# A change to a kernel

A Trainium2 kernel in raw Bass. Each change is traced through the code before it is run; then its result is given, and at the end why.

## The inputs

From the reference program:

~~~python
kernel_name = 'mk_rec_standalone_d1_rec_r8_6b3016'
~~~

The reference program's inputs, by name, type and shape:

~~~text
r_x: float32 [512, 40, 64]
L0_rec_Wq0: float32 [128, 64]
L0_rec_Wk0: float32 [128, 64]
L0_rec_Wv0: float32 [128, 64]
L0_rec_Wr0: float32 [128, 64]
L0_rec_lnw0: float32 [128]
L0_rec_lnb0: float32 [128]
L0_rec_Wq1: float32 [128, 128]
L0_rec_Wk1: float32 [128, 128]
L0_rec_Wv1: float32 [128, 128]
L0_rec_Wr1: float32 [128, 128]
L0_rec_lnw1: float32 [128]
L0_rec_lnb1: float32 [128]
L0_rec_Wq2: float32 [128, 128]
L0_rec_Wk2: float32 [128, 128]
L0_rec_Wv2: float32 [128, 128]
L0_rec_Wr2: float32 [128, 128]
L0_rec_lnw2: float32 [128]
L0_rec_lnb2: float32 [128]
L0_rec_Wf: float32 [1, 5120]
L0_rec_bf: float32 [1]
~~~

## The kernel

This version passes the check below.

~~~python
import concourse.bass as bass
from concourse import mybir
from contextlib import ExitStack
B, F, E0, D, H, HD, LAYERS = 512, 40, 64, 128, 2, 64, 3
SPT = 3
P = SPT * F
TILES = 4
SPG = SPT * TILES
TOK = TILES * P
STREAMS = 3
BODY = STREAMS * LAYERS
PASSES = -(-B // (SPG * STREAMS))
UNITS = PASSES * BODY
LAST_START = B - SPG
FULL = B // SPG
GROUPS = PASSES * STREAMS
TH = TILES * H
QW = P
QPAD = P - F
EPS = 1e-5
SCALE = 1.0 / HD ** 0.5
def build(nc, x, wq, wk, wv, wr, lnw, lnb, wf, bf, out):
    f32 = mybir.dt.float32
    ALU = mybir.AluOpType
    ACT = mybir.ActivationFunctionType
    AX = mybir.AxisListType
    ctx = ExitStack()
    with ctx:
        def sb(name, shape, dt=f32):
            return ctx.enter_context(nc.sbuf_tensor(name, shape, dt))
        def pb(name):
            return ctx.enter_context(nc.psum_tensor(name, [128, 512], f32))
        def sem(name):
            return ctx.enter_context(nc.semaphore(name))
        ident = sb("ident", [128, 128])
        in_sample = sb("in_sample", [P, SPT])
        ones = sb("ones", [128, 128])
        minus_half = sb("minus_half", [P, TILES])
        w_raw = sb("w_raw", [D, LAYERS, 4, D])
        w_t = sb("w_t", [D, LAYERS, 4, D])
        ln_w = sb("ln_w", [D, LAYERS])
        ln_b = sb("ln_b", [D, LAYERS])
        wf_rows = sb("wf_rows", [P, D])
        lnw_rows = sb("lnw_rows", [P, D])
        wf_scaled = sb("wf_scaled", [P, D])
        lnb_rows = sb("lnb_rows", [F, D])
        wfb = sb("wfb", [F, D])
        wfb_sum = sb("wfb_sum", [F, 1])
        bf_col = sb("bf_col", [128, 1])
        head_bias = sb("head_bias", [128, 1])
        x_in = sb("x_in", [P, STREAMS, TILES, E0])
        xt = sb("xt", [D, STREAMS, TOK])
        q_pad = sb("q_pad", [D, QPAD + SPG * QW])
        k_diag = sb("k_diag", [D, SPG, H, F])
        v_sb = sb("v_sb", [P, STREAMS, TILES * D])
        smax = sb("smax", [P, TH])
        shifted = sb("shifted", [P, TH, F])
        expd = sb("expd", [P, TH, F])
        ssum = sb("ssum", [P, TH])
        rsum = sb("rsum", [P, TH])
        rsum_own = sb("rsum_own", [P, TH, SPT])
        probs = sb("probs", [P, TH, SPT, F])
        probs_t = sb("probs_t", [P, TH, P])
        o_sb = sb("o_sb", [P, TILES, D])
        stats = sb("stats", [P, TILES, 6])
        mean_var = sb("mean_var", [P, TILES, 2])
        neg_mean = sb("neg_mean", [P, TILES])
        var_eps = sb("var_eps", [P, TILES])
        rstd = sb("rstd", [P, TILES])
        normed = sb("normed", [P, TILES, D])
        weighed = sb("weighed", [P, TILES, D])
        z = sb("z", [P, GROUPS * TILES])
        ZH = GROUPS * TILES // 2
        e_y = sb("e_y", [ZH, 2, SPT])
        d_y = sb("d_y", [ZH, 2, SPT])
        y = sb("y", [ZH, 2, SPT])
        q_ps, k_ps, v_ps, s_ps, pta_ps, ptb_ps, o_ps, xt_ps = (
            pb(n) for n in ("q_ps", "k_ps", "v_ps", "s_ps", "pta_ps", "ptb_ps", "o_ps", "xt_ps"))
        pt_ps = (pta_ps, ptb_ps)
        weights_in = sem("weights_in")
        small_in = sem("small_in")
        masks_zeroed = sem("masks_zeroed")
        masks_built = sem("masks_built")
        pads_zeroed = sem("pads_zeroed")
        wt_ready = sem("wt_ready")
        wt_copied = sem("wt_copied")
        wf_step = sem("wf_step")
        head_bias_ready = sem("head_bias_ready")
        head_bias_copied = sem("head_bias_copied")
        x_loaded = [sem(f"x_loaded{s}") for s in range(STREAMS)]
        xt_ready = sem("xt_ready")
        xt_copied = sem("xt_copied")
        q_ready = sem("q_ready")
        k_ready = sem("k_ready")
        v_ready = sem("v_ready")
        q_copied = sem("q_copied")
        k_copied = sem("k_copied")
        v_copied = sem("v_copied")
        scores_ready = sem("scores_ready")
        max_done = sem("max_done")
        shift_done = sem("shift_done")
        exp_done = sem("exp_done")
        sum_done = sem("sum_done")
        rsum_done = sem("rsum_done")
        rsum_own_done = sem("rsum_own_done")
        probs_done = [sem("probs_a_done"), sem("probs_b_done")]
        pt_ready = [sem("pta_ready"), sem("ptb_ready")]
        pt_copied = [sem("pta_copied"), sem("ptb_copied")]
        o_ready = sem("o_ready")
        relu_done = sem("relu_done")
        stats_done = sem("stats_done")
        mean_var_done = sem("mean_var_done")
        neg_mean_done = sem("neg_mean_done")
        var_eps_done = sem("var_eps_done")
        rstd_done = sem("rstd_done")
        normed_done = sem("normed_done")
        weighed_done = sem("weighed_done")
        z_done = sem("z_done")
        logits_ready = sem("logits_ready")
        head_step = sem("head_step")
        y_exp = sem("y_exp")
        y_ready = sem("y_ready")
        y_written = sem("y_written")
        waits_apart = {e.engine: sem(f"waits_apart_{n}")
                       for n, e in (("pool", nc.gpsimd), ("dve", nc.vector), ("pe", nc.tensor))}
        block = ctx.enter_context(nc.Block())
        def over_units(engine, slot, last):
            for j in range(BODY):
                slot(0, j)
            with engine.Fori(1, PASSES) as i:
                for j in range(BODY):
                    slot(i, j)
            last()
        def unit(i, j):
            return i * BODY + j
        def layer(j):
            return (j % BODY) // STREAMS
        def wait_apart(engine, semaphore, count):
            engine.wait_ge(semaphore, count)
            if not isinstance(count, int):
                engine.sem_inc(waits_apart[engine.engine], 1)
        def before(i, j, by=1):
            return (i, j - by) if j >= by else (i - 1, j - by + BODY)
        def exists(i, j, by=1):
            return not (isinstance(i, int) and i == 0 and j < by)
        def normalise(engine, half):
            own = slice(half * TILES, (half + 1) * TILES)
            engine.tensor_tensor(probs[:, own, :, :],
                                 expd[:, own, :].rearrange("p a (s f) -> p a s f", s=1).to_broadcast([P, TILES, SPT, F]),
                                 rsum_own[:, own, :].rearrange("p a (s f) -> p a s f", f=1).to_broadcast([P, TILES, SPT, F]),
                                 ALU.mult).then_inc(probs_done[half], 1)
        @block.sync
        def _(sp):
            for s in range(STREAMS):
                sp.dma_start(x_in[:, s, :, :], x[s * SPG:(s + 1) * SPG].rearrange("(t s) f e -> (s f) t e", t=TILES))\
                    .then_inc(x_loaded[s], 16)
            for l in range(LAYERS):
                for n, w in enumerate((wq, wk, wv, wr)):
                    sp.dma_start(w_raw[:, l, n, 0:w[l].shape[1]], w[l]).then_inc(weights_in, 16)
            with sp.Fori(1, FULL // STREAMS) as i:
                for s in range(STREAMS):
                    sp.wait_ge(xt_ready, unit(i, s) - BODY + 1)
                    sp.dma_start(x_in[:, s, :, :],
                                 x[bass.ds(i * (STREAMS * SPG) + s * SPG, SPG)].rearrange("(t s) f e -> (s f) t e", t=TILES))\
                        .then_inc(x_loaded[s], 16)
            for i in range(FULL // STREAMS, PASSES + 1):
                for s in range(STREAMS if i < PASSES else 1):
                    sp.wait_ge(xt_ready, unit(i, s) - BODY + 1)
                    sp.dma_start(x_in[:, s, :, :], x[LAST_START:B].rearrange("(t s) f e -> (s f) t e", t=TILES))\
                        .then_inc(x_loaded[s], 16)
            sp.wait_ge(y_ready, 1)
            full_rows = FULL * TILES
            done = 0
            for r0, r1, at in ((0, ZH, 0), (ZH, full_rows, ZH * SPT), (full_rows, full_rows + TILES, LAST_START)):
                half = r0 // ZH
                sp.dma_start(out[at:at + (r1 - r0) * SPT, 0].rearrange("(r s) -> r s", s=SPT),
                             y[r0 - half * ZH:r1 - half * ZH, half, :]).then_inc(y_written, 16)
                done += 16
                sp.wait_ge(y_written, done)
        @block.gpsimd
        def _(pool):
            for m in (ident, in_sample):
                pool.memset(m[:], 0.0 if m is ident else 1.0).then_inc(masks_zeroed, 1)
            pool.memset(ones[:], 1.0).then_inc(masks_built, 1)
            pool.memset(minus_half[:], -0.5).then_inc(masks_built, 1)
            pool.wait_ge(masks_zeroed, 2)
            pool.affine_select(out=ident[:], in_=ident[:], compare_op=ALU.not_equal, fill=1.0, base=0,
                               pattern=[[-1, 128]], channel_multiplier=1).then_inc(masks_built, 1)
            pool.affine_select(out=in_sample[:], in_=in_sample[:], compare_op=ALU.is_ge, fill=0.0, base=0,
                               pattern=[[-F, SPT]], channel_multiplier=1).then_inc(masks_zeroed, 1)
            pool.wait_ge(masks_zeroed, 3)
            pool.affine_select(out=in_sample[:], in_=in_sample[:], compare_op=ALU.is_ge, fill=0.0, base=F - 1,
                               pattern=[[F, SPT]], channel_multiplier=-1).then_inc(masks_built, 1)
            pool.wait_ge(small_in, 16 * (2 * LAYERS + SPT + 3))
            pool.tensor_tensor(wf_scaled[:], wf_rows[:], lnw_rows[:], ALU.mult).then_inc(wf_step, 1)
            pool.tensor_tensor(wfb[:], wf_rows[0:F, :], lnb_rows[:], ALU.mult).then_inc(wf_step, 1)
            pool.wait_ge(wf_step, 2)
            def finish(i, j):
                k = unit(i, j)
                wait_apart(pool, mean_var_done, k + 1)
                pool.tensor_scalar(var_eps[:], mean_var[:, :, 1], EPS, None, ALU.add).then_inc(var_eps_done, 1)
                pool.tensor_scalar(neg_mean[:], mean_var[:, :, 0], -1.0, None, ALU.mult).then_inc(neg_mean_done, 1)
                pool.wait_ge(var_eps_done, k + 1)
                pool.tensor_tensor(rstd[:], var_eps[:], minus_half[:], ALU.pow).then_inc(rstd_done, 1)
                pool.wait_ge(neg_mean_done, k + 1)
                wait_apart(pool, rstd_done, k + 1)
                for t in range(TILES):
                    ins = pool.tensor_scalar(normed[:, t, :], o_sb[:, t, :], neg_mean[:, t:t + 1],
                                             rstd[:, t:t + 1], ALU.add, ALU.mult)
                ins.then_inc(normed_done, 1)
                if layer(j) == LAYERS - 1:
                    pool.wait_ge(normed_done, k + 1)
                    group = i * STREAMS + j % STREAMS
                    if not (isinstance(group, int) and group == 0):
                        pool.wait_ge(z_done, group)
                    pool.tensor_tensor(weighed[:], normed[:],
                                       wf_scaled[:].rearrange("p (a d) -> p a d", a=1).to_broadcast([P, TILES, D]),
                                       ALU.mult).then_inc(weighed_done, 1)
            def slot(i, j):
                pool.wait_ge(rsum_own_done, unit(i, j) + 1)
                normalise(pool, 1)
                if exists(i, j):
                    finish(*before(i, j))
            over_units(pool, slot, lambda: finish(PASSES - 1, BODY - 1))
        @block.scalar
        def _(act):
            for l in range(LAYERS):
                act.dma_start(ln_w[:, l:l + 1], lnw[l].rearrange("(d a) -> d a", a=1)).then_inc(small_in, 16)
                act.dma_start(ln_b[:, l:l + 1], lnb[l].rearrange("(d a) -> d a", a=1)).then_inc(small_in, 16)
            for s in range(SPT):
                act.dma_start(wf_rows[s * F:(s + 1) * F, :], wf[0].rearrange("(f d) -> f d", d=D)).then_inc(small_in, 16)
            last = LAYERS - 1
            act.dma_start(lnw_rows[:], lnw[last].rearrange("(a d) -> a d", a=1).to_broadcast([P, D])).then_inc(small_in, 16)
            act.dma_start(lnb_rows[:], lnb[last].rearrange("(a d) -> a d", a=1).to_broadcast([F, D])).then_inc(small_in, 16)
            act.dma_start(bf_col[:], bf.rearrange("(a d) -> a d", a=1).to_broadcast([128, 1])).then_inc(small_in, 16)
            act.wait_ge(small_in, 16 * (2 * LAYERS + SPT + 3))
            def copy_xt(to, stream, src_layer):
                act.wait_ge(xt_ready, to + 1)
                if src_layer is None:
                    act.activation(xt[0:E0, stream, :], xt_ps[0:E0, 0:TOK], ACT.Copy).then_inc(xt_copied, 1)
                else:
                    act.activation(xt[:, stream, :], xt_ps[:, 0:TOK], ACT.Identity,
                                   scale=ln_w[:, src_layer:src_layer + 1],
                                   bias=ln_b[:, src_layer:src_layer + 1]).then_inc(xt_copied, 1)
            copy_xt(0, 0, None)
            act.wait_ge(pads_zeroed, 2)
            def slot(i, j):
                k = unit(i, j)
                q_view = q_pad[:, QPAD:].rearrange("p (n w) -> p n w", w=QW)[:, :, 0:F]
                act.wait_ge(q_ready, k + 1)
                act.activation(q_view, q_ps[:, 0:TOK].rearrange("p (n f) -> p n f", f=F), ACT.Copy).then_inc(q_copied, 1)
                act.wait_ge(k_ready, k + 1)
                for h in range(H):
                    ins = act.activation(k_diag[h * HD:(h + 1) * HD, :, h, :],
                                         k_ps[h * HD:(h + 1) * HD, 0:TOK].rearrange("p (n f) -> p n f", f=F), ACT.Copy)
                ins.then_inc(k_copied, 1)
                act.wait_ge(v_ready, k + 1)
                act.activation(v_sb[:, j % STREAMS, :], v_ps[0:P, :], ACT.Copy).then_inc(v_copied, 1)
                if exists(i, j):
                    copy_pt(k - 1)
                src = layer(j - 2)
                copy_xt(k + 1, (j + 1) % STREAMS, None if src == LAYERS - 1 else src)
                act.wait_ge(shift_done, k + 1)
                act.activation(expd[:], shifted[:], ACT.Exp, scale=SCALE).then_inc(exp_done, 1)
                if exists(i, j):
                    relu(k - 1)
            def copy_pt(k):
                act.wait_ge(pt_ready[1], k + 1)
                act.activation(probs_t[:, TILES:, :], pt_ps[1][0:P, 0:TOK].rearrange("p (a f) -> p a f", f=P), ACT.Copy)\
                    .then_inc(pt_copied[1], 1)
            def relu(k):
                act.wait_ge(o_ready, k + 1)
                if not (isinstance(k, int) and k == 0):
                    act.wait_ge(normed_done, k)
                act.activation(o_sb[:].rearrange("p t d -> p (t d)"), o_ps[0:P, :], ACT.Relu).then_inc(relu_done, 1)
            def last():
                copy_pt(UNITS - 1)
                relu(UNITS - 1)
            over_units(act, slot, last)
            act.wait_ge(logits_ready, 1)
            act.activation(e_y[:], s_ps[0:ZH, 0:2 * SPT].rearrange("p (a s) -> p a s", a=2), ACT.Exp,
                           scale=-1.0, bias=head_bias[0:ZH, :]).then_inc(y_exp, 1)
        @block.vector
        def _(dve):
            dve.memset(q_pad[:], 0.0).then_inc(pads_zeroed, 1)
            dve.memset(k_diag[:].rearrange("p n h f -> p (n h f)"), 0.0).then_inc(pads_zeroed, 1)
            dve.wait_ge(masks_built, 4)
            for l in range(LAYERS):
                dve.wait_ge(wt_ready, l + 1)
                rows = E0 if l == 0 else D
                dve.tensor_copy(w_t[0:rows, l, :, :].rearrange("p n d -> p (n d)"), (s_ps, o_ps, q_ps)[l][0:rows, :])\
                    .then_inc(wt_copied, 1)
            dve.wait_ge(wf_step, 2)
            dve.tensor_reduce(wfb_sum[:], wfb[:], AX.X, ALU.add).then_inc(wf_step, 1)
            dve.wait_ge(head_bias_ready, 1)
            dve.tensor_scalar(head_bias[:], k_ps[:, 0:1], bf_col[:, 0:1], -1.0, ALU.add, ALU.mult)\
                .then_inc(head_bias_copied, 1)
            def copy_pt(k):
                dve.wait_ge(pt_ready[0], k + 1)
                dve.tensor_copy(probs_t[:, 0:TILES, :], pt_ps[0][0:P, 0:TOK].rearrange("p (a f) -> p a f", f=P))\
                    .then_inc(pt_copied[0], 1)
            def moments(k):
                dve.wait_ge(relu_done, k + 1)
                for t in range(TILES):
                    ins = dve.bn_stats(stats[:, t, :], o_sb[:, t, :])
                ins.then_inc(stats_done, 1)
                wait_apart(dve, stats_done, k + 1)
                for t in range(TILES):
                    ins = dve.bn_aggr(mean_var[:, t, :], stats[:, t, :])
                ins.then_inc(mean_var_done, 1)
            def read_out(i, j):
                group = i * STREAMS + j % STREAMS
                dve.wait_ge(weighed_done, group + 1)
                dve.tensor_reduce(z[:, bass.ds(group * TILES, TILES)], weighed[:], AX.X, ALU.add).then_inc(z_done, 1)
            def slot(i, j):
                k = unit(i, j)
                if exists(i, j):
                    copy_pt(k - 1)
                dve.wait_ge(scores_ready, k + 1)
                s_view = s_ps[0:P, 0:TH * F].rearrange("p (a f) -> p a f", f=F)
                dve.tensor_reduce(smax[:], s_view, AX.X, ALU.max).then_inc(max_done, 1)
                dve.wait_ge(max_done, k + 1)
                dve.tensor_tensor(shifted[:], s_view,
                                  smax[:].rearrange("p (a b) -> p a b", b=1).to_broadcast([P, TH, F]),
                                  ALU.subtract).then_inc(shift_done, 1)
                dve.wait_ge(exp_done, k + 1)
                dve.tensor_reduce(ssum[:], expd[:], AX.X, ALU.add).then_inc(sum_done, 1)
                dve.wait_ge(sum_done, k + 1)
                dve.reciprocal(rsum[:], ssum[:]).then_inc(rsum_done, 1)
                dve.wait_ge(rsum_done, k + 1)
                dve.tensor_tensor(rsum_own[:],
                                  rsum[:].rearrange("p (a b) -> p a b", b=1).to_broadcast([P, TH, SPT]),
                                  in_sample[:].rearrange("p (a b) -> p a b", a=1).to_broadcast([P, TH, SPT]),
                                  ALU.mult).then_inc(rsum_own_done, 1)
                dve.wait_ge(rsum_own_done, k + 1)
                normalise(dve, 0)
                if exists(i, j):
                    moments(k - 1)
                if exists(i, j, 2) and layer(j - 2) == LAYERS - 1:
                    read_out(*before(i, j, 2))
            def last():
                copy_pt(UNITS - 1)
                moments(UNITS - 1)
                read_out(PASSES - 1, BODY - 2)
                read_out(PASSES - 1, BODY - 1)
            over_units(dve, slot, last)
            dve.wait_ge(y_exp, 1)
            dve.tensor_scalar(d_y[:], e_y[:], 1.0, None, ALU.add).then_inc(head_step, 1)
            dve.wait_ge(head_step, 1)
            dve.reciprocal(y[:], d_y[:]).then_inc(y_ready, 1)
        @block.tensor
        def _(pe):
            pe.wait_ge(masks_built, 4)
            def transpose_x(to, stream, loaded):
                wait_apart(pe, x_loaded[stream], loaded)
                for t in range(TILES):
                    ins = pe.transpose(xt_ps[0:E0, t * P:(t + 1) * P], x_in[:, stream, t, :], ident[0:P, 0:P])
                ins.then_inc(xt_ready, 1)
            transpose_x(0, 0, 16)
            pe.wait_ge(weights_in, 16 * 4 * LAYERS)
            for l in range(LAYERS):
                rows = E0 if l == 0 else D
                for n in range(4):
                    ins = pe.transpose((s_ps, o_ps, q_ps)[l][0:rows, n * D:(n + 1) * D],
                                       w_raw[:, l, n, 0:rows], ident[:])
                ins.then_inc(wt_ready, 1)
            pe.wait_ge(wf_step, 3)
            pe.matmul(k_ps[:, 0:1], ones[0:F, :], wfb_sum[:], start=True, stop=True).then_inc(head_bias_ready, 1)
            pe.wait_ge(wt_copied, LAYERS)
            pe.wait_ge(head_bias_copied, 1)
            def project_qk(k, j):
                rows = E0 if layer(j) == 0 else D
                pe.wait_ge(xt_copied, k + 1)
                pe.matmul(q_ps[:, 0:TOK], w_t[0:rows, layer(j), 0, :], xt[0:rows, j % STREAMS, :], start=True, stop=True)\
                    .then_inc(q_ready, 1)
                pe.matmul(k_ps[:, 0:TOK], w_t[0:rows, layer(j), 1, :], xt[0:rows, j % STREAMS, :], start=True, stop=True)\
                    .then_inc(k_ready, 1)
            def scores(k):
                pe.wait_ge(q_copied, k + 1)
                pe.wait_ge(k_copied, k + 1)
                for t in range(TILES):
                    for s in range(SPT):
                        n = t * SPT + s
                        at = QPAD + n * QW - s * F
                        ins = pe.matmul(s_ps[0:P, t * H * F:(t + 1) * H * F], q_pad[:, at:at + P],
                                        k_diag[:, n, :, :].rearrange("p h f -> p (h f)"),
                                        start=(s == 0), stop=(s == SPT - 1))
                ins.then_inc(scores_ready, 1)
            def project_v(k, j):
                rows = E0 if layer(j) == 0 else D
                if not (isinstance(k, int) and k == 0):
                    pe.wait_ge(v_copied, k)
                for t in range(TILES):
                    ins = pe.matmul(v_ps[0:P, t * D:(t + 1) * D], xt[0:rows, j % STREAMS, t * P:(t + 1) * P],
                                    w_t[0:rows, layer(j), 2, :], start=True, stop=True)
                ins.then_inc(v_ready, 1)
            def project_r(k, j):
                rows = E0 if layer(j) == 0 else D
                if not (isinstance(k, int) and k == 0):
                    pe.wait_ge(relu_done, k)
                for t in range(TILES):
                    pe.matmul(o_ps[0:P, t * D:(t + 1) * D], xt[0:rows, j % STREAMS, t * P:(t + 1) * P],
                              w_t[0:rows, layer(j), 3, :], start=(t == 0), stop=False, skip_group_check=True)
            def transpose_probs(k):
                for half in range(2):
                    pe.wait_ge(probs_done[half], k + 1)
                    for a in range(TILES):
                        src = probs[:, half * TILES + a, :, :].rearrange("p s f -> p (s f)")
                        ins = pe.transpose(pt_ps[half][0:P, a * P:(a + 1) * P], src, ident[0:P, 0:P])
                    ins.then_inc(pt_ready[half], 1)
            def attend(k, j):
                pe.wait_ge(v_copied, k + 1)
                for half in range(2):
                    pe.wait_ge(pt_copied[half], k + 1)
                    for a in range(TILES):
                        th = half * TILES + a
                        ins = pe.matmul(o_ps[0:P, th * HD:(th + 1) * HD], probs_t[:, th, :],
                                        v_sb[:, j % STREAMS, th * HD:(th + 1) * HD], start=False, stop=True, skip_group_check=True)
                ins.then_inc(o_ready, 1)
            def transpose_input(i, j):
                k = unit(i, j)
                if layer(j - 2) == LAYERS - 1:
                    group_pass = i + (1 if j == BODY - 1 else 0)
                    transpose_x(k + 1, (j + 1) % STREAMS, 16 * group_pass + 16)
                else:
                    pe.wait_ge(normed_done, k - 1)
                    for t in range(TILES):
                        ins = pe.transpose(xt_ps[:, t * P:(t + 1) * P], normed[:, t, :], ident[0:P, 0:P])
                    ins.then_inc(xt_ready, 1)
            def slot(i, j):
                k = unit(i, j)
                project_qk(k, j)
                if exists(i, j):
                    project_r(k - 1, j - 1)
                project_v(k, j)
                if exists(i, j):
                    transpose_probs(k - 1)
                scores(k)
                transpose_input(i, j)
                if exists(i, j):
                    attend(k - 1, j - 1)
            def last():
                project_r(UNITS - 1, BODY - 1)
                transpose_probs(UNITS - 1)
                attend(UNITS - 1, BODY - 1)
            over_units(pe, slot, last)
            pe.wait_ge(z_done, GROUPS)
            for half in range(2):
                ins = pe.matmul(s_ps[0:ZH, half * SPT:(half + 1) * SPT], z[:, half * ZH:(half + 1) * ZH],
                                in_sample[:], start=True, stop=True)
            ins.then_inc(logits_ready, 1)
_PRE = "L0_rec_"
_INS = ["r_x"] + [_PRE + n + str(l) for n in ("Wq", "Wk", "Wv", "Wr", "lnw", "lnb") for l in range(LAYERS)] + \
    [_PRE + "Wf", _PRE + "bf"]
def kernel(**inputs):
    import numpy as _np
    import concourse.bacc as _bacc
    from concourse import mybir as _mybir
    from concourse.bass_utils import run_bass_kernel_spmd as _run
    nc = _bacc.Bacc("TRN2", target_bir_lowering=False, num_devices=1)
    arrays, aps = {}, {}
    for name in _INS:
        a = _np.ascontiguousarray(inputs[name])
        arrays[f"in_{name}"] = a
        aps[name] = nc.dram_tensor(f"in_{name}", a.shape, _mybir.dt.from_np(a.dtype), kind="ExternalInput").ap()
    out = nc.dram_tensor("out_y", (B, 1), _mybir.dt.float32, kind="ExternalOutput").ap()
    per_layer = [[aps[_PRE + n + str(l)] for l in range(LAYERS)] for n in ("Wq", "Wk", "Wv", "Wr", "lnw", "lnb")]
    build(nc, aps["r_x"], *per_layer, aps[_PRE + "Wf"], aps[_PRE + "bf"], out)
    r = _run(nc, [arrays], core_ids=[0])
    return r.results[0]["out_y"]
~~~

## The check

Each version is built for the chip and then run in the instruction-level simulator with its race detector on. The run must end, and the outputs must be finite and agree with the reference within bounds. A version can fail by a data race, a semaphore race, a deadlock, NaN or inf, wrong values, a read of memory that it has not written, or a refusal by the build. The simulator fills memory that was never written with NaN and refuses most reads of bytes that still belong to an earlier tile.

## Change 1, to the kernel above

~~~diff
--- before.py
+++ after.py
@@ -18,9 +18,12 @@
 QW = P
 QPAD = P - F
 EPS = 1e-5
-SCALE = 1.0 / HD ** 0.5
+Q, K, V, R = range(4)
+W_SCALE = 64.0
+SCALE = 1.0 / HD ** 0.5 / W_SCALE ** 2
 def build(nc, x, wq, wk, wv, wr, lnw, lnb, wf, bf, out):
     f32 = mybir.dt.float32
+    f16 = mybir.dt.float16
     ALU = mybir.AluOpType
     ACT = mybir.ActivationFunctionType
     AX = mybir.AxisListType
@@ -38,6 +41,12 @@
         minus_half = sb("minus_half", [P, TILES])
         w_raw = sb("w_raw", [D, LAYERS, 4, D])
         w_t = sb("w_t", [D, LAYERS, 4, D])
+        w_ln = sb("w_ln", [D, LAYERS, 4, D])
+        w_hi = sb("w_hi", [D, LAYERS, 4, D], f16)
+        w_lo = sb("w_lo", [D, LAYERS, 4, D], f16)
+        lnb_cols = sb("lnb_cols", [D, LAYERS, P])
+        qk_bias = sb("qk_bias", [D, LAYERS, 2])
+        v_bias = sb("v_bias", [P, LAYERS, D])
         ln_w = sb("ln_w", [D, LAYERS])
         ln_b = sb("ln_b", [D, LAYERS])
         wf_rows = sb("wf_rows", [P, D])
@@ -49,7 +58,8 @@
         bf_col = sb("bf_col", [128, 1])
         head_bias = sb("head_bias", [128, 1])
         x_in = sb("x_in", [P, STREAMS, TILES, E0])
-        xt = sb("xt", [D, STREAMS, TOK])
+        xt_hi = sb("xt_hi", [D, STREAMS, TOK], f16)
+        xt_lo = sb("xt_lo", [D, STREAMS, TOK], f16)
         q_pad = sb("q_pad", [D, QPAD + SPG * QW])
         k_diag = sb("k_diag", [D, SPG, H, F])
         v_sb = sb("v_sb", [P, STREAMS, TILES * D])
@@ -77,6 +87,7 @@
         q_ps, k_ps, v_ps, s_ps, pta_ps, ptb_ps, o_ps, xt_ps = (
             pb(n) for n in ("q_ps", "k_ps", "v_ps", "s_ps", "pta_ps", "ptb_ps", "o_ps", "xt_ps"))
         pt_ps = (pta_ps, ptb_ps)
+        wt_ps = (s_ps, o_ps, q_ps)
         weights_in = sem("weights_in")
         small_in = sem("small_in")
         masks_zeroed = sem("masks_zeroed")
@@ -84,12 +95,17 @@
         pads_zeroed = sem("pads_zeroed")
         wt_ready = sem("wt_ready")
         wt_copied = sem("wt_copied")
+        w_step = sem("w_step")
+        w_lo_done = sem("w_lo_done")
+        biases_ready = sem("biases_ready")
+        biases_copied = sem("biases_copied")
         wf_step = sem("wf_step")
         head_bias_ready = sem("head_bias_ready")
         head_bias_copied = sem("head_bias_copied")
         x_loaded = [sem(f"x_loaded{s}") for s in range(STREAMS)]
         xt_ready = sem("xt_ready")
-        xt_copied = sem("xt_copied")
+        xt_hi_copied = sem("xt_hi_copied")
+        xt_lo_copied = sem("xt_lo_copied")
         q_ready = sem("q_ready")
         k_ready = sem("k_ready")
         v_ready = sem("v_ready")
@@ -135,6 +151,8 @@
             return i * BODY + j
         def layer(j):
             return (j % BODY) // STREAMS
+        def in_rows(j):
+            return E0 if layer(j) == 0 else D
         def wait_apart(engine, semaphore, count):
             engine.wait_ge(semaphore, count)
             if not isinstance(count, int):
@@ -198,7 +216,7 @@
             def finish(i, j):
                 k = unit(i, j)
                 wait_apart(pool, mean_var_done, k + 1)
-                pool.tensor_scalar(var_eps[:], mean_var[:, :, 1], EPS, None, ALU.add).then_inc(var_eps_done, 1)
+                pool.tensor_scalar(var_eps[:], mean_var[:, :, 1], EPS * W_SCALE ** 2, None, ALU.add).then_inc(var_eps_done, 1)
                 pool.tensor_scalar(neg_mean[:], mean_var[:, :, 0], -1.0, None, ALU.mult).then_inc(neg_mean_done, 1)
                 pool.wait_ge(var_eps_done, k + 1)
                 pool.tensor_tensor(rstd[:], var_eps[:], minus_half[:], ALU.pow).then_inc(rstd_done, 1)
@@ -234,40 +252,37 @@
             act.dma_start(lnb_rows[:], lnb[last].rearrange("(a d) -> a d", a=1).to_broadcast([F, D])).then_inc(small_in, 16)
             act.dma_start(bf_col[:], bf.rearrange("(a d) -> a d", a=1).to_broadcast([128, 1])).then_inc(small_in, 16)
             act.wait_ge(small_in, 16 * (2 * LAYERS + SPT + 3))
-            def copy_xt(to, stream, src_layer):
+            def copy_xt_hi(to, stream, rows):
                 act.wait_ge(xt_ready, to + 1)
-                if src_layer is None:
-                    act.activation(xt[0:E0, stream, :], xt_ps[0:E0, 0:TOK], ACT.Copy).then_inc(xt_copied, 1)
-                else:
-                    act.activation(xt[:, stream, :], xt_ps[:, 0:TOK], ACT.Identity,
-                                   scale=ln_w[:, src_layer:src_layer + 1],
-                                   bias=ln_b[:, src_layer:src_layer + 1]).then_inc(xt_copied, 1)
-            copy_xt(0, 0, None)
+                act.activation(xt_hi[0:rows, stream, :], xt_ps[0:rows, 0:TOK], ACT.Copy).then_inc(xt_hi_copied, 1)
+            copy_xt_hi(0, 0, E0)
             act.wait_ge(pads_zeroed, 2)
+            act.wait_ge(biases_copied, 2 + LAYERS)
             def slot(i, j):
                 k = unit(i, j)
                 q_view = q_pad[:, QPAD:].rearrange("p (n w) -> p n w", w=QW)[:, :, 0:F]
                 act.wait_ge(q_ready, k + 1)
-                act.activation(q_view, q_ps[:, 0:TOK].rearrange("p (n f) -> p n f", f=F), ACT.Copy).then_inc(q_copied, 1)
+                act.activation(q_view, q_ps[:, 0:TOK].rearrange("p (n f) -> p n f", f=F), ACT.Identity,
+                               bias=qk_bias[:, layer(j), Q:Q + 1]).then_inc(q_copied, 1)
                 act.wait_ge(k_ready, k + 1)
                 for h in range(H):
-                    ins = act.activation(k_diag[h * HD:(h + 1) * HD, :, h, :],
-                                         k_ps[h * HD:(h + 1) * HD, 0:TOK].rearrange("p (n f) -> p n f", f=F), ACT.Copy)
+                    rows = slice(h * HD, (h + 1) * HD)
+                    ins = act.activation(k_diag[rows, :, h, :], k_ps[rows, 0:TOK].rearrange("p (n f) -> p n f", f=F),
+                                         ACT.Identity, bias=qk_bias[rows, layer(j), K:K + 1])
                 ins.then_inc(k_copied, 1)
-                act.wait_ge(v_ready, k + 1)
-                act.activation(v_sb[:, j % STREAMS, :], v_ps[0:P, :], ACT.Copy).then_inc(v_copied, 1)
                 if exists(i, j):
                     copy_pt(k - 1)
-                src = layer(j - 2)
-                copy_xt(k + 1, (j + 1) % STREAMS, None if src == LAYERS - 1 else src)
+                copy_xt_hi(k + 1, (j + 1) % STREAMS, in_rows(j + 1))
                 act.wait_ge(shift_done, k + 1)
                 act.activation(expd[:], shifted[:], ACT.Exp, scale=SCALE).then_inc(exp_done, 1)
                 if exists(i, j):
                     relu(k - 1)
             def copy_pt(k):
-                act.wait_ge(pt_ready[1], k + 1)
-                act.activation(probs_t[:, TILES:, :], pt_ps[1][0:P, 0:TOK].rearrange("p (a f) -> p a f", f=P), ACT.Copy)\
-                    .then_inc(pt_copied[1], 1)
+                for half in range(2):
+                    act.wait_ge(pt_ready[half], k + 1)
+                    act.activation(probs_t[:, half * TILES:(half + 1) * TILES, :],
+                                   pt_ps[half][0:P, 0:TOK].rearrange("p (a f) -> p a f", f=P), ACT.Copy)\
+                        .then_inc(pt_copied[half], 1)
             def relu(k):
                 act.wait_ge(o_ready, k + 1)
                 if not (isinstance(k, int) and k == 0):
@@ -285,20 +300,42 @@
             dve.memset(q_pad[:], 0.0).then_inc(pads_zeroed, 1)
             dve.memset(k_diag[:].rearrange("p n h f -> p (n h f)"), 0.0).then_inc(pads_zeroed, 1)
             dve.wait_ge(masks_built, 4)
+            dve.wait_ge(small_in, 16 * (2 * LAYERS + SPT + 3))
+            dve.memset(qk_bias[:, 0, :], 0.0).then_inc(biases_copied, 1)
+            dve.memset(v_bias[:, 0, :], 0.0).then_inc(biases_copied, 1)
+            for l in range(LAYERS - 1):
+                dve.tensor_scalar(lnb_cols[:, l + 1, :], ones[:, 0:P], ln_b[:, l:l + 1], None, ALU.mult).then_inc(w_step, 1)
             for l in range(LAYERS):
+                rows = slice(0, E0 if l == 0 else D)
                 dve.wait_ge(wt_ready, l + 1)
-                rows = E0 if l == 0 else D
-                dve.tensor_copy(w_t[0:rows, l, :, :].rearrange("p n d -> p (n d)"), (s_ps, o_ps, q_ps)[l][0:rows, :])\
-                    .then_inc(wt_copied, 1)
+                w_of = [w[rows, l, :, :].rearrange("p n d -> p (n d)") for w in (w_t, w_ln, w_hi, w_lo)]
+                dve.tensor_scalar(w_of[0], wt_ps[l][rows, :], W_SCALE, None, ALU.mult).then_inc(wt_copied, 1)
+                dve.wait_ge(wt_copied, l + 1)
+                base = LAYERS - 1 + 2 * l
+                if l == 0:
+                    dve.tensor_copy(w_of[1], w_of[0]).then_inc(w_step, 1)
+                else:
+                    dve.tensor_scalar(w_of[1], w_of[0], ln_w[:, l - 1:l], None, ALU.mult).then_inc(w_step, 1)
+                dve.wait_ge(w_step, base + 1)
+                dve.tensor_copy(w_of[2], w_of[1]).then_inc(w_step, 1)
+                dve.wait_ge(w_step, base + 2)
+                dve.tensor_tensor(w_of[3], w_of[1], w_of[2], ALU.subtract).then_inc(w_lo_done, 1)
+            dve.wait_ge(biases_ready, 1)
+            dve.tensor_copy(qk_bias[:, 1:, :], k_ps[:, 0:2 * (LAYERS - 1)].rearrange("p (l n) -> p l n", n=2))\
+                .then_inc(biases_copied, 1)
+            for l in range(1, LAYERS):
+                dve.tensor_copy(v_bias[:, l, :], pt_ps[l - 1][0:P, 0:D]).then_inc(biases_copied, 1)
             dve.wait_ge(wf_step, 2)
             dve.tensor_reduce(wfb_sum[:], wfb[:], AX.X, ALU.add).then_inc(wf_step, 1)
             dve.wait_ge(head_bias_ready, 1)
-            dve.tensor_scalar(head_bias[:], k_ps[:, 0:1], bf_col[:, 0:1], -1.0, ALU.add, ALU.mult)\
+            dve.tensor_scalar(head_bias[:], v_ps[:, 0:1], bf_col[:, 0:1], -1.0, ALU.add, ALU.mult)\
                 .then_inc(head_bias_copied, 1)
-            def copy_pt(k):
-                dve.wait_ge(pt_ready[0], k + 1)
-                dve.tensor_copy(probs_t[:, 0:TILES, :], pt_ps[0][0:P, 0:TOK].rearrange("p (a f) -> p a f", f=P))\
-                    .then_inc(pt_copied[0], 1)
+            def copy_xt_lo(to, stream, rows):
+                dve.wait_ge(xt_hi_copied, to + 1)
+                dve.tensor_tensor(xt_lo[0:rows, stream, :], xt_ps[0:rows, 0:TOK], xt_hi[0:rows, stream, :],
+                                  ALU.subtract).then_inc(xt_lo_copied, 1)
+            copy_xt_lo(0, 0, E0)
+            dve.wait_ge(biases_copied, 2 + LAYERS)
             def moments(k):
                 dve.wait_ge(relu_done, k + 1)
                 for t in range(TILES):
@@ -314,8 +351,11 @@
                 dve.tensor_reduce(z[:, bass.ds(group * TILES, TILES)], weighed[:], AX.X, ALU.add).then_inc(z_done, 1)
             def slot(i, j):
                 k = unit(i, j)
-                if exists(i, j):
-                    copy_pt(k - 1)
+                dve.wait_ge(v_ready, k + 1)
+                dve.tensor_tensor(v_sb[:, j % STREAMS, :].rearrange("p (t d) -> p t d", d=D),
+                                  v_ps[0:P, :].rearrange("p (t d) -> p t d", d=D),
+                                  v_bias[:, layer(j):layer(j) + 1, :].to_broadcast([P, TILES, D]),
+                                  ALU.add).then_inc(v_copied, 1)
                 dve.wait_ge(scores_ready, k + 1)
                 s_view = s_ps[0:P, 0:TH * F].rearrange("p (a f) -> p a f", f=F)
                 dve.tensor_reduce(smax[:], s_view, AX.X, ALU.max).then_inc(max_done, 1)
@@ -323,6 +363,7 @@
                 dve.tensor_tensor(shifted[:], s_view,
                                   smax[:].rearrange("p (a b) -> p a b", b=1).to_broadcast([P, TH, F]),
                                   ALU.subtract).then_inc(shift_done, 1)
+                copy_xt_lo(k + 1, (j + 1) % STREAMS, in_rows(j + 1))
                 dve.wait_ge(exp_done, k + 1)
                 dve.tensor_reduce(ssum[:], expd[:], AX.X, ALU.add).then_inc(sum_done, 1)
                 dve.wait_ge(sum_done, k + 1)
@@ -339,7 +380,6 @@
                 if exists(i, j, 2) and layer(j - 2) == LAYERS - 1:
                     read_out(*before(i, j, 2))
             def last():
-                copy_pt(UNITS - 1)
                 moments(UNITS - 1)
                 read_out(PASSES - 1, BODY - 2)
                 read_out(PASSES - 1, BODY - 1)
@@ -361,20 +401,42 @@
             for l in range(LAYERS):
                 rows = E0 if l == 0 else D
                 for n in range(4):
-                    ins = pe.transpose((s_ps, o_ps, q_ps)[l][0:rows, n * D:(n + 1) * D],
-                                       w_raw[:, l, n, 0:rows], ident[:])
+                    ins = pe.transpose(wt_ps[l][0:rows, n * D:(n + 1) * D], w_raw[:, l, n, 0:rows], ident[:])
                 ins.then_inc(wt_ready, 1)
+            pe.wait_ge(wt_copied, LAYERS)
+            pe.wait_ge(w_step, LAYERS - 1)
+            for l in range(1, LAYERS):
+                for n in (Q, K):
+                    pe.matmul(k_ps[:, 2 * (l - 1) + n:2 * (l - 1) + n + 1], w_t[:, l, n, :], ln_b[:, l - 1:l],
+                              start=True, stop=True)
+                for n in (V, R):
+                    ins = pe.matmul(pt_ps[l - 1][0:P, 0:D], lnb_cols[:, l, :], w_t[:, l, n, :], start=(n == V), stop=(n == R))
+            ins.then_inc(biases_ready, 1)
             pe.wait_ge(wf_step, 3)
-            pe.matmul(k_ps[:, 0:1], ones[0:F, :], wfb_sum[:], start=True, stop=True).then_inc(head_bias_ready, 1)
-            pe.wait_ge(wt_copied, LAYERS)
+            pe.matmul(v_ps[:, 0:1], ones[0:F, :], wfb_sum[:], start=True, stop=True).then_inc(head_bias_ready, 1)
             pe.wait_ge(head_bias_copied, 1)
+            pe.wait_ge(biases_copied, 2 + LAYERS)
+            pe.wait_ge(w_lo_done, LAYERS)
             def project_qk(k, j):
-                rows = E0 if layer(j) == 0 else D
-                pe.wait_ge(xt_copied, k + 1)
-                pe.matmul(q_ps[:, 0:TOK], w_t[0:rows, layer(j), 0, :], xt[0:rows, j % STREAMS, :], start=True, stop=True)\
-                    .then_inc(q_ready, 1)
-                pe.matmul(k_ps[:, 0:TOK], w_t[0:rows, layer(j), 1, :], xt[0:rows, j % STREAMS, :], start=True, stop=True)\
-                    .then_inc(k_ready, 1)
+                rows = slice(0, in_rows(j))
+                x_hi, x_lo = (x[rows, j % STREAMS, :] for x in (xt_hi, xt_lo))
+                pe.wait_ge(xt_hi_copied, k + 1)
+                for n, bank in ((Q, q_ps), (K, k_ps)):
+                    pe.matmul(bank[:, 0:TOK], w_hi[rows, layer(j), n, :], x_hi, start=True, stop=False)
+                    pe.matmul(bank[:, 0:TOK], w_lo[rows, layer(j), n, :], x_hi, start=False, stop=False)
+                    if n == Q:
+                        pe.wait_ge(xt_lo_copied, k + 1)
+                    pe.matmul(bank[:, 0:TOK], w_hi[rows, layer(j), n, :], x_lo, start=False, stop=True)\
+                        .then_inc(q_ready if n == Q else k_ready, 1)
+            def project_tokens(j, n, bank, last_stop):
+                rows = slice(0, in_rows(j))
+                for t in range(TILES):
+                    x_hi, x_lo = (x[rows, j % STREAMS, t * P:(t + 1) * P] for x in (xt_hi, xt_lo))
+                    to = bank[0:P, t * D:(t + 1) * D]
+                    pe.matmul(to, x_hi, w_hi[rows, layer(j), n, :], start=(t == 0), stop=False, skip_group_check=True)
+                    pe.matmul(to, x_hi, w_lo[rows, layer(j), n, :], start=False, stop=False, skip_group_check=True)
+                    ins = pe.matmul(to, x_lo, w_hi[rows, layer(j), n, :], start=False, stop=last_stop, skip_group_check=True)
+                return ins
             def scores(k):
                 pe.wait_ge(q_copied, k + 1)
                 pe.wait_ge(k_copied, k + 1)
@@ -387,20 +449,13 @@
                                         start=(s == 0), stop=(s == SPT - 1))
                 ins.then_inc(scores_ready, 1)
             def project_v(k, j):
-                rows = E0 if layer(j) == 0 else D
                 if not (isinstance(k, int) and k == 0):
                     pe.wait_ge(v_copied, k)
-                for t in range(TILES):
-                    ins = pe.matmul(v_ps[0:P, t * D:(t + 1) * D], xt[0:rows, j % STREAMS, t * P:(t + 1) * P],
-                                    w_t[0:rows, layer(j), 2, :], start=True, stop=True)
-                ins.then_inc(v_ready, 1)
+                project_tokens(j, V, v_ps, True).then_inc(v_ready, 1)
             def project_r(k, j):
-                rows = E0 if layer(j) == 0 else D
                 if not (isinstance(k, int) and k == 0):
                     pe.wait_ge(relu_done, k)
-                for t in range(TILES):
-                    pe.matmul(o_ps[0:P, t * D:(t + 1) * D], xt[0:rows, j % STREAMS, t * P:(t + 1) * P],
-                              w_t[0:rows, layer(j), 3, :], start=(t == 0), stop=False, skip_group_check=True)
+                project_tokens(j, R, o_ps, False)
             def transpose_probs(k):
                 for half in range(2):
                     pe.wait_ge(probs_done[half], k + 1)
~~~

### Trace

1. Hunks in order.
- Constants: `Q, K, V, R`, `W_SCALE = 64`, and SCALE divided by 64².
- Buffers: `w_ln`, `w_hi`/`w_lo` (f16), `lnb_cols`, `qk_bias`, `v_bias`; `xt` becomes `xt_hi`/`xt_lo` (f16); `wt_ps` names three banks.
- Semaphores: `w_step`, `w_lo_done`, `biases_ready`, `biases_copied`, `xt_hi_copied`, `xt_lo_copied`.
- Pool: epsilon times 64².
- ScalarE: copies `xt_hi`, adds the q/k bias, takes both probs_t halves, drops the v copy.
- VectorE: builds weights and biases, makes `xt_lo`, takes the v copy, drops its probs_t copy; head bias moves from k_ps to v_ps.
- TensorE: bias matmuls into k_ps and pta/ptb; each projection becomes three f16 matmuls.

2. Is the algebra preserved? Layer 0 gives 64q and 64k, so scores carry 64², which SCALE removes. v and r carry 64, so o_sb is 64 times larger, its variance 64² larger, and `EPS * W_SCALE ** 2` matches; normed is unscaled. For l ≥ 1, `w_ln` is w_t times `ln_w[:, l-1]` per input row, and the bias is w_tᵀ·ln_b. For q and k it is a column. For v, `lnb_cols` as stationary gives [120,128] with the same row everywhere. V and R biases are summed into v_bias. Attention weights sum to 1, so the V part passes through once and the R part is added once. The head still uses lnw_rows and lnb_rows on normed. Consistent.

3. Precision. w is split into f16 high and low parts, and only lo·lo is dropped, about 2^-22 relative. With factor 64, low parts sit well above the f16 subnormal floor for weights near 0.1. x_lo of a value near 1 is about 2^-12 with a tiny absolute error. Overflow of 65504 would need enormous weights or inputs. Input statistics are not printed, but ordinary ones fit.

4. Setup counts. `w_step`: two from lnb_cols, then two per layer with base = 2, 4, 6. For l=0 the waits are 3 and 4; for l=2 they are 7 and 8. Each matches the increment directly before. `wt_copied` reaches l+1 before w_ln reads w_t. `biases_copied`: 2 memsets + 1 + 2 = 5 = 2 + LAYERS. `w_lo_done` reaches 3. All increments of each come from VectorE alone.

5. Does TensorE read ln_b before it lands? It does not wait on small_in, but `pe.wait_ge(w_step, LAYERS - 1)` needs the lnb_cols writes, which follow VectorE's wait for all 12 small DMAs (16·12 = 192). The same chain covers lnb_cols; `wt_copied` ≥ 3 covers w_t. Layer 0 leaves rows 64..127 of w_t, w_hi and w_lo unwritten, but every layer-0 read stops at `in_rows` = 64, and the bias loop starts at l=1.

6. Bias PSUM groups. k_ps columns 0,1 (l=1) and 2,3 (l=2) each use start=True. The Trainium skill's PSUM page says first_mm clears bits, not data, so earlier finished columns survive. The V/R pair in pta or ptb is start then accumulate, with nothing else in that bank between. VectorE reads after the last matmul's `biases_ready`; matmuls complete in program order by the TensorE page. Its `(l n)` view has order Q,K per layer, matching 2(l-1)+n.

7. Can setup hang? TensorE waits wt_copied 3, which needs only wt_ready, issued earlier. VectorE then waits biases_ready, then wf_step 2 (Pool, needing small_in), then raises it to 3; TensorE continues to the v_ps head matmul. VectorE answers and reaches `copy_xt_lo(0,...)`, which needs xt_hi_copied 1; ScalarE does that before waiting on biases_copied. No cycle.

8. Bank reuse after setup. TensorE waits head_bias_copied, biases_copied 5 and w_lo_done 3 before its loop, so s_ps, o_ps, q_ps, k_ps, pta, ptb and v_ps have been read. ScalarE waits 5 before reading qk_bias, and VectorE waits 5 before v_bias. Closed.

9. xt_ps now has two readers. ScalarE reads, increments xt_hi_copied; VectorE waits for that and reads, so they never overlap. TensorE's next overwrite in slot k comes after project_qk(k), which waited xt_hi_copied and xt_lo_copied ≥ k+1. At k=0 both are 1 before unit 1's transpose. At the last slot k=134 both are 135, then 136 for the extra unit, and the sync loop loads its x.

10. xt_hi/xt_lo reuse. Unit k+1 uses the stream of k-2, last read by project_r(k-2) in TensorE slot k-1. The copy waits xt_ready k+2, raised later on TensorE in order; VectorE follows by xt_hi_copied k+2. Closed. Rows: j=8 gives in_rows(9) = layer 0 = 64, and transpose_input at j=8 takes x; j=2 gives layer 1, 128 rows, from normed. j=0 and 1 have layer(j-2) = 2, taking x for layer-0 units. All agree.

11. v path. VectorE reads v_ps after v_ready k+1; project_v(k+1) waits v_copied k+1. v_sb slot j%3 was last read by attend(k-3), before v_ready k+1 on TensorE. In v_ps only the first of 12 matmuls has start; it clears the 2 KiB bank over all four quadrants touched by 120 partitions. Each later column block's first matmul finds clear bits and overwrites, the next two add. o_ps works alike, and attend then adds onto set bits.

12. Moved probs_t copy. ScalarE waits pt_ready[half] k for unit k-1; attend(k-2), the earlier reader, precedes that in TensorE order. The pt banks are rewritten only after attend's pt_copied waits. VectorE lost its pt_ready[0] wait: was anything resting on it? Rewriting rsum_own and probs is still behind scores_ready k+1, which follows both probs_done waits and transposes of k-1. expd is rewritten after ScalarE has waited pt_ready[1], hence after Pool's normalise. Closed.

13. Loop deadlock at k=5. TensorE project_qk(5) needs xt_lo_copied 6, made in VectorE slot 4 after shift(4), from scores(4). That copy needs xt_hi_copied 6, from ScalarE slot 4 before its shift wait, needing xt_ready 6 from TensorE slot 4 after scores(4), which needs normed_done 3 = finish(2) in Pool slot 3. VectorE slot 5 starts with v_ready 6, needing v_copied 5 and earlier work only. relu_done for project_r(4) is relu(3) in ScalarE slot 4, from attend(3). No backward edge.

14. Operand legality. v_bias add and xt_lo subtract each have one PSUM input; the weight subtract has two SBUF inputs both starting at partition 0. f16 outputs go to SBUF. Both matmul operands are f16 with fp32 PSUM output. k bias pointers use the same 64-row slices as their data. Pool touches no PSUM. New SBUF is about 24 KiB on a total well below 100 KiB. Register-valued waits remain of existing form; why `wait_apart` is used in some places is not shown by the lines, leaving a small residual risk at the build.

15. Weighing: no fault follows from any step. The riskiest new access is VectorE's second read of xt_ps against TensorE's next transpose, closed by `pe.wait_ge(xt_lo_copied, k + 1)`. The forecast is that the version passes.

Verdict before the run: it passes the check (chance of passing: 88 in 100).

### Result

The version passed the check.

## Why change 1 passed

A near version deadlocked:

~~~text
DeadlockException: Deadlock detected!
simulate(): machine quiescent with 20 timeline(s) still parked — deadlock:
  core 0 I-139: parked on SemWait { wait: SyncWait { sync_type: semaphore, id: 132, ant_name: Some("rsum_own_done"), wait_mode: sem_ge_imm, wait_value: Some(1), wait_reg: None }, receive_overhead_ns: 35 }
  core 0 I-1408: parked on SemWait { wait: SyncWait { sync_type: semaphore, id: 111, ant_name: Some("wf_step"), wait_mode: sem_ge_imm, wait_value: Some(3), wait_reg: None }, receive_overhead_ns: 29 }
[cut]
~~~

From that version to this one:

~~~diff
--- before.py
+++ after.py
@@ -404,6 +404,4 @@
                     ins = pe.transpose(wt_ps[l][0:rows, n * D:(n + 1) * D], w_raw[:, l, n, 0:rows], ident[:])
                 ins.then_inc(wt_ready, 1)
-            pe.wait_ge(wf_step, 3)
-            pe.matmul(v_ps[:, 0:1], ones[0:F, :], wfb_sum[:], start=True, stop=True).then_inc(head_bias_ready, 1)
             pe.wait_ge(wt_copied, LAYERS)
             pe.wait_ge(w_step, LAYERS - 1)
@@ -415,4 +413,6 @@
                     ins = pe.matmul(pt_ps[l - 1][0:P, 0:D], lnb_cols[:, l, :], w_t[:, l, n, :], start=(n == V), stop=(n == R))
             ins.then_inc(biases_ready, 1)
+            pe.wait_ge(wf_step, 3)
+            pe.matmul(v_ps[:, 0:1], ones[0:F, :], wfb_sum[:], start=True, stop=True).then_inc(head_bias_ready, 1)
             pe.wait_ge(head_bias_copied, 1)
             pe.wait_ge(biases_copied, 2 + LAYERS)
~~~

The easiest place to break was the setup order on TensorE against VectorE. VectorE runs `dve.wait_ge(biases_ready, 1)` before `dve.tensor_reduce(wfb_sum[:], wfb[:], AX.X, ALU.add).then_inc(wf_step, 1)`, the increment that takes `wf_step` from Pool's 2 to 3. TensorE must therefore issue the bias matmuls with `ins.then_inc(biases_ready, 1)` before `pe.wait_ge(wf_step, 3)`, and this version does. Those matmuls need only `wt_copied` 3 and `w_step` 2, both produced by VectorE before it waits for `biases_ready`.

The near version put `pe.wait_ge(wf_step, 3)` and the head matmul first. TensorE waited for 3, and VectorE, which alone could supply it, waited for `biases_ready` from behind that wait. The message shows a wait on `wf_step` for 3, which is TensorE's line, and one on `rsum_own_done` for 1, which is Pool's first slot and a consequence. VectorE's wait is likely among the cut entries.

The rule comes from the code and the message: an engine stopped at a wait cannot reach its own later increment, so two engines must not stop at waits each of which needs an increment that the other makes only after its own stopped wait.

On a chip. No chip run of this version is shown, and a pass in the simulator leaves that open.

The trace in hindsight. The forecast was right, and step 7 decided it by following `wt_copied`, `biases_ready`, `wf_step` and `head_bias_ready` across the engines.

Two steps hold false words. Step 7 says `wt_copied` 3 "needs only wt_ready". VectorE also passes `masks_built` 4, `small_in` 192 and its own `w_step` waits first; none depends on TensorE's stopped part, so the conclusion stands. Step 14 says "New SBUF is about 24 KiB". Recounted per partition: 6144 + 3072 + 3072 + 1440 + 24 + 1536 = 15288 bytes, about 15 KiB, with `xt_hi` and `xt_lo` together equal to the old `xt` at 5760.

The result settles the input-range doubt of step 3 for the check's inputs, and the build doubt of step 14.

To carry over. When a change adds a setup handshake between two engines, list each engine's waits and increments in program order and check that every increment a wait needs comes before any wait that depends on that waiting engine's later work.
